# A change to a kernel

A Trainium2 kernel in raw Bass. Each change is traced through the code before it is run; then its result is given, and at the end why.

## The inputs

From the reference program:

~~~python
kernel_name = 'mk_adaln_ffn_d2_seqx_r4_bd82c9'
~~~

The reference program's inputs, by name, type and shape:

~~~text
x: float32 [64, 64, 1024]
cond_128: float32 [64, 128]
fside_S_0: float32 [64]
L0_cond_weight: float32 [64, 16, 9]
L0_cond_c_weight: float32 [64, 128]
L0_ffn_W_base: float32 [1024, 1024]
L0_ffn_b_base: float32 [1024]
L0_ffn_W_router: float32 [8, 1024]
L0_ffn_lora_A: float32 [8, 16, 1024]
L0_ffn_lora_B: float32 [8, 1024, 16]
L1_cond_W0: float32 [128, 128]
L1_cond_b0: float32 [128]
L1_cond_W1: float32 [128, 128]
L1_cond_b1: float32 [128]
L1_cond_W2: float32 [128, 8]
L1_cond_b2: float32 [8]
L1_cond_weight: float32 [8, 64, 64, 1]
L1_cond_bias_k: float32 [8, 64]
L1_ffn_W_base: float32 [1024, 1024]
L1_ffn_b_base: float32 [1024]
L1_ffn_W_gate: float32 [8, 1024]
L1_ffn_W_thr: float32 [1024]
L1_ffn_b_thr: float32 [1]
L1_ffn_A_w: float32 [8, 16, 1024]
L1_ffn_B_w: float32 [8, 1024, 16]
~~~

## The kernel

This version passes the check below.

~~~python
from contextlib import ExitStack
import concourse.bass as bass
from concourse import mybir
F32 = mybir.dt.float32
F16 = mybir.dt.float16
ALU = mybir.AluOpType
ACT = mybir.ActivationFunctionType
AX = mybir.AxisListType
P = 128
NB, CH, L = 64, 64, 1024
D = CH * 2
TILES = NB // 2
KT = L // P
PH = 8
NGRP, CG, TAPS = 4, 16, 9
NNG = 2 * NGRP
BLK = L // PH + 1
BLKP = BLK + 1
EXP, RANK = 8, 16
ER = EXP * RANK
CD, HID, NK = 128, 128, 8
HALF = L // 2
G0W, G1W = ER + EXP, ER + EXP + 1
WROW = 1168
STAGES = 4
S_CONV = 4.0
S_W = 1024.0
S_AGG = 64.0
S_HW = 2.0 / S_W
PSUM0 = 1.0 / (S_CONV * S_W)
PSUM1 = 1.0 / S_W
TINY = 1.1754944e-38
MAX_THR = 0.125
def wait(eng, sem, n):
    if isinstance(n, int) and n <= 0:
        return
    eng.wait_ge(sem, n)
class Step:
    def __init__(self, j, off, known=None):
        self.j, self.off, self.known = j, off, known
    def tile(self, d=0):
        return self.known[self.off + d] if self.known else self.j * 2 + self.off + d
    def pair(self, d=0):
        return self.j + (self.off + d) // 2
    def slot(self, d=0):
        return (self.off + d) % 2
    def there(self, d=0):
        return self.known is not None or 0 <= self.tile(d) < TILES
    def is_tile(self, n, d=0):
        return self.known is None and self.tile(d) == n
def pipeline(eng, body, loop_to, reach):
    for j in (-1, 0, 1):
        for off in (0, 1):
            body(Step(j, off))
    with eng.Fori(2, loop_to) as j:
        known = {n: j * 2 + n for n in range(reach[0], reach[1] + 1)}
        for count in known.values():
            eng.compute_val(count)
        for off in (0, 1):
            body(Step(j, off, known))
    for j in range(loop_to, TILES // 2 + 1):
        for off in (0, 1):
            body(Step(j, off))
def adaln_ffn(nc, x, cond_t, fside, conv_w, w_l0, lora_b0, b_l0, mlp_w, mlp_b2, kern_w, kern_b,
              w_l1, lora_b1, b_l1, b_thr, out):
    with ExitStack() as ctx:
        def sb(name, shape, dt=F32, stack=ctx):
            return stack.enter_context(nc.sbuf_tensor(name, shape, dt))
        def sem(name):
            return ctx.enter_context(nc.semaphore(name))
        w0 = sb("w0", [P, KT, 2, WROW], F16)
        bh = [sb(f"b{i}h", [P, L], F16) for i in range(2)]
        bl = [sb(f"b{i}l", [P, L], F16) for i in range(2)]
        toep_h = sb("toep_h", [P, 2 * PH, CH], F16)
        toep_l = sb("toep_l", [P, 2 * PH, CH], F16)
        ctxb = sb("ctxb", [P, NB * CH])
        aggb = sb("aggb", [P, NB * CH])
        agg_t = sb("agg_t", [P, TILES, CH])
        row16 = sb("row16", [P, 2, CH], F16)
        brow = [sb(f"brow{i}", [P, L]) for i in range(2)]
        ident = sb("ident", [P, P])
        sel = sb("sel", [P, NB], F16)
        tie = sb("tie", [P, EXP, EXP])
        bthr = sb("bthr", [P, 1])
        nthr = sb("nthr", [P, 1])
        x_in = sb("x_in", [P, 2, L])
        xb_all = sb("xb_all", [P, 2 * L])
        xb = xb_all[:, :].rearrange("p (s l) -> p s l", s=2)
        xs = sb("xs", [P, 2, PH, 2, BLKP], F16)
        xp = sb("xp", [P, 2, NNG, 2, BLKP], F16)
        act32 = sb("act32", [P, KT, D])
        yh = sb("yh", [P, KT, D], F16)
        yl = sb("yl", [P, KT, D], F16)
        zh = sb("zh", [P, KT, D], F16)
        zl = sb("zl", [P, KT, D], F16)
        x1 = sb("x1", [P, 2, L])
        x1h = sb("x1h", [P, L], F16)
        x1l = sb("x1l", [P, L], F16)
        aggh = sb("aggh", [P, D], F16)
        aggl = sb("aggl", [P, D], F16)
        stage = sb("stage", [P, STAGES - 1, WROW])
        lg = sb("lg", [P, EXP + 1])
        nmax = sb("nmax", [P, 1])
        ex = sb("ex", [P, EXP])
        dif = sb("dif", [P, EXP, EXP])
        gtm = sb("gtm", [P, EXP, EXP])
        rank = sb("rank", [P, EXP])
        wsel = sb("wsel", [P, EXP])
        wsum = sb("wsum", [P, 2])
        wden = sb("wden", [P, 1])
        winv = sb("winv", [P, 2])
        thr = sb("thr", [P, 1])
        hw = sb("hw", [P, ER])
        hwh = sb("hwh", [P, D], F16)
        hwl = sb("hwl", [P, D], F16)
        with ExitStack() as pre:
            kw = sb("kw", [NK, CH, CH], F32, pre)
            kb = sb("kb", [NK, CH], F32, pre)
            cond = sb("cond", [CD, NB + CH], F32, pre)
            embt, cwt = cond[:, 0:NB], cond[:, NB:NB + CH]
            fsb = sb("fsb", [NB, CH], F32, pre)
            row32 = sb("row32", [NB, 2, CH], F32, pre)
            mlp = sb("mlp", [HID, 2 * HID + NK + 2], F32, pre)
            mw0, mw1, mw2 = mlp[:, 0:HID], mlp[:, HID:2 * HID], mlp[:, 2 * HID:2 * HID + NK]
            mb0, mb1 = (mlp[:, c:c + 1] for c in (2 * HID + NK, 2 * HID + NK + 1))
            mb2 = sb("mb2", [NB, NK], F32, pre)
            h1 = sb("h1", [HID, NB], F32, pre)
            h2 = sb("h2", [HID, NB], F32, pre)
            alg = sb("alg", [NB, NK], F32, pre)
            anm = sb("anm", [NB, 1], F32, pre)
            aex = sb("aex", [NB, NK], F32, pre)
            asum = sb("asum", [NB, 1], F32, pre)
            ainv = sb("ainv", [NB, 1], F32, pre)
            att = sb("att", [NB, NK], F32, pre)
            attt = sb("attt", [NK, NB], F32, pre)
        w1 = sb("w1", [P, KT, 2, WROW], F16)
        toep = x1[:, 0, :].rearrange("p (c o) -> p c o", o=CH)
        acc = [ctx.enter_context(nc.psum_tensor(f"acc{i}", [P, L], F32)) for i in range(2)]
        mix = ctx.enter_context(nc.psum_tensor("mix", [P, L], F32))
        gat = ctx.enter_context(nc.psum_tensor("gat", [P, HALF], F32))
        hwt = ctx.enter_context(nc.psum_tensor("hwt", [P, HALF], F32))
        s_zero = sem("s_zero")
        s_const = sem("s_const")
        s_toep = sem("s_toep")
        s_cond = sem("s_cond")
        s_mlp = sem("s_mlp")
        s_kern = sem("s_kern")
        s_rows = sem("s_rows")
        s_nthr = sem("s_nthr")
        s_toep_h = sem("s_toep_h")
        s_toep_l = sem("s_toep_l")
        s_row_mm = sem("s_row_mm")
        s_row = sem("s_row")
        s_bcast = sem("s_bcast")
        s_bcast_out = sem("s_bcast_out")
        s_mlp_mm = sem("s_mlp_mm")
        s_mlp_act = sem("s_mlp_act")
        s_mlp_dve = sem("s_mlp_dve")
        s_agg = sem("s_agg")
        s_agg_out = sem("s_agg_out")
        s_first = [sem(f"s_first{i}") for i in range(STAGES)]
        s_stage = [sem(f"s_stage{i}") for i in range(STAGES)]
        s_split_h = sem("s_split_h")
        s_split_l = sem("s_split_l")
        s_x = [sem(f"s_xin{i}") for i in range(2)]
        s_xh = sem("s_xh")
        s_xl = sem("s_xl")
        s_xp = [sem(f"s_xp{i}") for i in range(2)]
        s_xb = sem("s_xb")
        s_conv = sem("s_conv")
        s_y32 = sem("s_y32")
        s_yh = sem("s_yh")
        s_yl = sem("s_yl")
        s_g = [sem("s_g0"), sem("s_g1")]
        s_lg = [sem("s_lg0"), sem("s_lg1")]
        s_ex = [sem("s_ex0"), sem("s_ex1")]
        s_dve = sem("s_dve")
        s_hw = [sem("s_hw0"), sem("s_hw1")]
        s_ht = [sem("s_ht0"), sem("s_ht1")]
        s_hth = [sem("s_hth0"), sem("s_hth1")]
        s_htl = [sem("s_htl0"), sem("s_htl1")]
        s_acc = [sem("s_acc0"), sem("s_acc1")]
        s_x1 = sem("s_x1")
        s_x1h = sem("s_x1h")
        s_x1l = sem("s_x1l")
        s_x1b = sem("s_x1b")
        s_aggh = sem("s_aggh")
        s_aggl = sem("s_aggl")
        s_z = sem("s_z")
        s_z32 = sem("s_z32")
        s_zh = sem("s_zh")
        s_zl = sem("s_zl")
        s_o = sem("s_o")
        s_out = [sem(f"s_out{i}") for i in range(2)]
        def weights(src, dst, width):
            return [(src[:, k, :], dst[:, k, 0, 0:width], dst[:, k, 1, 0:width], width) for k in range(KT)]
        lora = [(b, bh[i][:, :], bl[i][:, :], L) for i, b in enumerate((lora_b0, lora_b1))]
        first, second = weights(w_l0, w0, L + G0W), weights(w_l1, w1, L + G1W)
        pieces = first + lora[:1] + second[5:] + lora[1:] + second[:5]
        LAYER0 = KT + 1
        CLEAR = LAYER0 + 4
        slots = [n % STAGES if n < LAYER0 else (n + 1) % (STAGES - 1) for n in range(len(pieces))]
        LAST_IN_XB = max(n for n in range(len(pieces)) if slots[n] == STAGES - 1)
        def staged(n):
            width = pieces[n][3]
            return stage[:, slots[n], 0:width] if slots[n] < STAGES - 1 else xb_all[:, 0:width]
        def landed(eng, n):
            if n < STAGES:
                eng.wait_ge(s_first[n], 16)
            else:
                eng.wait_ge(s_stage[slots[n]], 16 * slots[STAGES:n + 1].count(slots[n]))
        def put_stage(eng, n):
            before = [m for m in range(n) if slots[m] == slots[n]]
            if before:
                eng.wait_ge(s_split_h, before[-1] + 1)
                eng.wait_ge(s_split_l, before[-1] + 1)
            eng.dma_start(staged(n), pieces[n][0]).then_inc((s_stage if before else s_first)[slots[n]], 16)
        def spreads(s):
            return s.is_tile(1) or s.is_tile(2) or s.is_tile(3)
        def by_phase(slot):
            v = x_in[:, slot, :].rearrange("p (b f) -> p f b", f=PH)
            return ((v[:, PH // 2:PH, :], 0, PH // 2, 1), (v[:, 0:PH // 2, :], PH // 2, PH, 0))
        conv_out = mix[:, :].rearrange("p (g c o) -> p g c o", g=NNG, c=PH)
        y_out = act32[:, :, :].rearrange("p c (g o) -> p g c o", g=NNG)
        def row_of(tab, n):
            return tab[:, bass.ds(n * D, D)] if not isinstance(n, int) else tab[:, n * D:(n + 1) * D]
        def agg_of(h, n):
            part = agg_t[h * CH:(h + 1) * CH, bass.ds(n, 1), :] if not isinstance(n, int) else \
                agg_t[h * CH:(h + 1) * CH, n:n + 1, :]
            return part.rearrange("p a o -> p (a o)")
        def rows(ap, n):
            return ap[bass.ds(n * D, D), :] if not isinstance(n, int) else ap[n * D:(n + 1) * D, :]
        block = ctx.enter_context(nc.Block())
        @block.sync
        def _(sp):
            def load_x(slot, n):
                sp.dma_start(x_in[:, slot, :], rows(x, n)).then_inc(s_x[slot], 16)
            sp.dma_start(cond[:, :], cond_t).then_inc(s_cond, 16)
            load_x(0, 0)
            sp.dma_start(x1[:, 0, :], bass.AP(conv_w.tensor, conv_w.offset, [
                [conv_w.shape[1] * CH, CG], [CH, PH], [1, 2 * PH * CH]])).then_inc(s_toep, 16)
            sp.dma_start(fsb[:, :], fside.partition_broadcast(NB)).then_inc(s_cond, 16)
            def body(s):
                if s.there(-2):
                    wait(sp, s_o, s.tile(-1))
                if s.is_tile(-1):
                    for n in (LAYER0, LAYER0 + 1):
                        put_stage(sp, n)
                if s.is_tile(0):
                    for n in (LAYER0 + 3, LAYER0 + 4):
                        put_stage(sp, n)
                if s.known:
                    wait(sp, s_xb, s.tile(2))
                if s.there(2):
                    wait(sp, s_xh, s.tile(3))
                    wait(sp, s_xl, s.tile(3))
                    wait(sp, s_conv, s.tile(1))
                    for g in range(NNG):
                        sp.dma_start(xp[:, s.slot(), g, :, :].rearrange("p h b -> p (h b)"),
                                     xs[g * CG:(g + 1) * CG, s.slot(), :, :, :]
                                     .rearrange("i f h b -> i f (h b)")).then_inc(s_xp[s.slot()], 16)
                if s.is_tile(-2):
                    load_x(1, 1)
                    for n in range(STAGES, LAYER0):
                        put_stage(sp, n)
                if s.is_tile(-1):
                    for n in range(LAYER0 + 2, LAYER0 + 3):
                        put_stage(sp, n)
                if s.is_tile(0):
                    for n in range(LAYER0 + 5, 2 * LAYER0):
                        put_stage(sp, n)
                if s.there(-2):
                    sp.dma_start(rows(out, s.tile(-2)), stage[:, s.slot(), 0:L]).then_inc(s_out[s.slot()], 16)
                if s.there(3) and not s.is_tile(1, 3):
                    if not s.known:
                        wait(sp, s_xb, s.tile(2))
                    load_x(s.slot(3), s.tile(3))
            pipeline(sp, body, TILES // 2 - 2, (-2, 4))
            for p in range(2):
                sp.wait_ge(s_out[p], 16 * TILES // 2)
        @block.gpsimd
        def _(pool):
            for dst, src in ((mlp, mlp_w), (mb2, mlp_b2.partition_broadcast(NB))):
                pool.dma_start(dst[:, :], src).then_inc(s_mlp, 16)
            put_stage(pool, 0)
            nc.gpsimd.memset(sel[:, :], 0.0).then_inc(s_const, 1)
            nc.gpsimd.memset(ident[:, :], 0.0).then_inc(s_const, 1)
            pool.wait_ge(s_const, 2)
            for h in range(2):
                nc.gpsimd.affine_select(out=sel[:, :], in_=sel[:, :], compare_op=ALU.not_equal, fill=1.0,
                                        base=-h * NB, pattern=[[-1, NB]], channel_multiplier=1)\
                    .then_inc(s_const, 1)
                pool.wait_ge(s_const, 3 + h)
            nc.gpsimd.affine_select(out=ident[:, :], in_=ident[:, :], compare_op=ALU.not_equal, fill=1.0,
                                    base=0, pattern=[[-1, P]], channel_multiplier=1).then_inc(s_const, 1)
            for dst, src in ((kb[:, :], kern_b), (kw[:, :, :], kern_w)):
                pool.dma_start(dst, src).then_inc(s_kern, 16)
            for n in range(1, STAGES):
                put_stage(pool, n)
            for dst, src in ((bthr, b_thr), (brow[0], b_l0), (brow[1], b_l1)):
                if dst is brow[0]:
                    pool.wait_ge(s_split_h, 4)
                pool.dma_start(dst[:, :], src.partition_broadcast(P)).then_inc(s_rows, 16)
            nc.gpsimd.memset(tie[:, :, :], 0.0).then_inc(s_const, 1)
            nc.gpsimd.memset(aggh[:, :], 0.0).then_inc(s_const, 1)
            nc.gpsimd.memset(aggl[:, :], 0.0).then_inc(s_const, 1)
            pool.wait_ge(s_const, 6)
            nc.gpsimd.affine_select(out=tie[:, :, :], in_=tie[:, :, :], compare_op=ALU.is_ge, fill=-TINY,
                                    base=0, pattern=[[-1, EXP], [1, EXP]], channel_multiplier=0)\
                .then_inc(s_const, 1)
            def body(s):
                if s.there(0):
                    wait(pool, s_x1, s.tile(1))
                    wait(pool, s_x1h, s.tile(1))
                    wait(pool, s_x1l, s.tile(1))
                    if s.is_tile(0):
                        pool.wait_ge(s_rows, 16 * 3)
                    nc.gpsimd.tensor_tensor(x1[:, s.slot(), :], x1[:, s.slot(), :], brow[1][:, :], ALU.add)\
                        .then_inc(s_x1b, 1)
                if s.there(2):
                    wait(pool, s_x[s.slot()], (s.pair(2) + 1) * 16)
                    wait(pool, s_x1, s.tile(1))
                    if s.is_tile(0, 2):
                        pool.wait_ge(s_rows, 16 * 3)
                        pool.wait_ge(s_split_h, LAST_IN_XB + 1)
                        pool.wait_ge(s_split_l, LAST_IN_XB + 1)
                    nc.gpsimd.tensor_tensor(xb[:, s.slot(), :], x_in[:, s.slot(), :], brow[0][:, :], ALU.add)\
                        .then_inc(s_xb, 1)
            pipeline(pool, body, TILES // 2 - 1, (1, 4))
        @block.scalar
        def _(act):
            def split_high(n):
                if n == CLEAR:
                    act.wait_ge(s_agg, 2)
                landed(act, n)
                nc.scalar.activation(pieces[n][1], staged(n), ACT.Copy, scale=S_W).then_inc(s_split_h, 1)
            def rows_out(n):
                act.wait_ge(s_bcast, n + 1)
                k = n // 2
                nc.scalar.activation((ctxb, aggb)[n % 2][:, k * L:(k + 1) * L], acc[1][:, :], ACT.Copy)\
                    .then_inc(s_bcast_out, 1)
            def agg_out(r):
                act.wait_ge(s_agg, r + 1)
                for q in range(2):
                    for e in range(2):
                        src = acc[1][q * CH:(q + 1) * CH, :].rearrange("p (o b) -> p b o", b=NB)
                        a = nc.scalar.activation(agg_t[e * CH:(e + 1) * CH, :, 32 * r + q:32 * r + 32:2],
                                                 src[:, e:NB:2, :], ACT.Copy)
                a.then_inc(s_agg_out, 1)
            def split_x(s):
                wait(act, s_x[s.slot()], (s.pair(2) + 1) * 16)
                if s.there(0):
                    wait(act, s_xp[s.slot()], (s.pair() + 1) * 16 * NNG)
                for n, (src, f0, f1, b0) in enumerate(by_phase(s.slot())):
                    a = nc.scalar.activation(xs[:, s.slot(), f0:f1, 0, b0:b0 + BLK - 1], src, ACT.Copy)
                a.then_inc(s_xh, 1)
            def prelude():
                act.wait_ge(s_mlp, 16 * 2)
                act.wait_ge(s_mlp_mm, 1)
                nc.scalar.activation(h1[:, :], hwt[:, 0:NB], ACT.Gelu, bias=mb0[:, 0:1]).then_inc(s_mlp_act, 1)
                act.wait_ge(s_toep, 16)
                nc.scalar.activation(toep_h[:, :, :], toep[:, :, :], ACT.Copy, scale=S_CONV).then_inc(s_toep_h, 1)
                act.wait_ge(s_mlp_mm, 2)
                nc.scalar.activation(h2[:, :], gat[:, 0:NB], ACT.Gelu, bias=mb1[:, 0:1]).then_inc(s_mlp_act, 1)
                rows_out(0)
                split_high(0)
                split_high(1)
                act.wait_ge(s_mlp_dve, 2)
                nc.scalar.activation(aex[:, :], alg[:, :], ACT.Exp, bias=anm[:, 0:1], accum_out=asum[:, 0:1])\
                    .then_inc(s_mlp_act, 1)
                for n in range(2, 5):
                    split_high(n)
            def body(s):
                def z_high():
                    wait(act, s_z32, s.tile(0))
                    nc.scalar.activation(zh[:, :, :], act32[:, :, :], ACT.Copy).then_inc(s_zh, 1)
                if s.there(-1) and not s.is_tile(1):
                    z_high()
                if s.there(0):
                    wait(act, s_lg[0], s.tile(1))
                    nc.scalar.activation(ex[:, :], lg[:, 0:EXP], ACT.Exp, bias=nmax[:, 0:1])\
                        .then_inc(s_ex[0], 1)
                if spreads(s):
                    rows_out(2 * s.tile())
                if s.is_tile(1):
                    z_high()
                if s.there(2) and not s.is_tile(1, 2):
                    if s.is_tile(0, 2):
                        act.wait_ge(s_zero, 2)
                    split_x(s)
                if s.is_tile(-2):
                    prelude()
                if s.is_tile(1):
                    for n in range(LAYER0 + 6, LAYER0 + 8):
                        split_high(n)
                if s.there(0):
                    wait(act, s_ht[0], s.tile(1))
                    nc.scalar.activation(hwh[:, :], hwt[:, 0:D], ACT.Copy, scale=S_HW).then_inc(s_hth[0], 1)
                if s.is_tile(1):
                    for n in range(LAYER0 + 8, 2 * LAYER0):
                        split_high(n)
                if s.there(1):
                    wait(act, s_y32, s.tile(2))
                    nc.scalar.activation(yh[:, :, :], act32[:, :, :], ACT.Copy).then_inc(s_yh, 1)
                if spreads(s):
                    rows_out(2 * s.tile() + 1)
                if s.is_tile(-1):
                    split_high(5)
                    split_x(s)
                    split_high(6)
                    rows_out(1)
                    split_high(7)
                    agg_out(0)
                    split_high(8)
                    split_high(9)
                    agg_out(1)
                    split_high(10)
                if s.there(0):
                    if s.is_tile(0):
                        act.wait_ge(s_agg_out, 2)
                        act.wait_ge(s_const, 8)
                    else:
                        wait(act, s_z, s.tile(0))
                    for h in range(2):
                        a = nc.scalar.activation(aggh[h * CH:(h + 1) * CH, h * CH:(h + 1) * CH],
                                                 agg_of(h, s.tile()), ACT.Copy, scale=S_AGG)
                    a.then_inc(s_aggh, 1)
                    wait(act, s_x1, s.tile(1))
                    nc.scalar.activation(x1h[:, :], x1[:, s.slot(), :], ACT.Copy).then_inc(s_x1h, 1)
                if s.is_tile(0):
                    for n in range(LAYER0 + 2, LAYER0 + 6):
                        split_high(n)
                if s.there(-1):
                    wait(act, s_lg[1], s.tile(0))
                    nc.scalar.activation(ex[:, :], lg[:, 0:EXP], ACT.Exp, bias=nmax[:, 0:1],
                                         accum_out=wsum[:, 0:1]).then_inc(s_ex[1], 1)
                    nc.scalar.activation(wsum[:, 1:2], lg[:, EXP:EXP + 1], ACT.Exp, scale=-1.0,
                                         bias=nthr[:, 0:1]).then_inc(s_ex[1], 1)
                    wait(act, s_ht[1], s.tile(0))
                    nc.scalar.activation(hwh[:, :], hwt[:, 0:D], ACT.Copy, scale=S_HW).then_inc(s_hth[1], 1)
            pipeline(act, body, TILES // 2 - 1, (-1, 4))
        @block.vector
        def _(dve):
            def low(dst, full, high, scale, done):
                return nc.vector.scalar_tensor_tensor(out=dst, in0=full, scalar=scale, in1=high,
                                                      op0=ALU.mult, op1=ALU.subtract).then_inc(done, 1)
            def split_low(n):
                dve.wait_ge(s_split_h, n + 1)
                low(pieces[n][2], staged(n), pieces[n][1], S_W, s_split_l)
            def split_rows(n):
                dve.wait_ge(s_row_mm, n + 1)
                src = (gat[0:NB, 128:128 + CH], hwt[0:NB, 128:128 + CH])[n]
                scale = (S_CONV, 1.0)[n]
                if n == 0:
                    dve.wait_ge(s_cond, 16 * 2)
                    nc.vector.tensor_tensor(row32[:, n, :], src, fsb[:, :], ALU.add)\
                        .then_inc(s_row, 1)
                else:
                    nc.vector.tensor_copy(row32[:, n, :], src).then_inc(s_row, 1)
                dve.wait_ge(s_row, 3 * n + 1)
                nc.vector.tensor_scalar(row16[0:NB, n, :], row32[:, n, :], scale, None, ALU.mult)\
                    .then_inc(s_row, 1)
                dve.wait_ge(s_row, 3 * n + 2)
                low(row16[NB:P, n, :], row32[:, n, :], row16[0:NB, n, :], scale, s_row)
            def prelude():
                dve.wait_ge(s_toep_h, 1)
                low(toep_l[:, :, :], toep[:, :, :], toep_h[:, :, :], S_CONV, s_toep_l)
                dve.wait_ge(s_mlp_mm, 3)
                nc.vector.tensor_tensor(alg[:, :], hwt[0:NB, 256:256 + NK], mb2[:, :], ALU.add)\
                    .then_inc(s_mlp_dve, 1)
                dve.wait_ge(s_mlp_dve, 1)
                nc.vector.tensor_reduce(anm[:, :], alg[:, :], AX.X, ALU.max, negate=True).then_inc(s_mlp_dve, 1)
                split_low(0)
                split_low(1)
                dve.wait_ge(s_mlp_act, 3)
                nc.vector.reciprocal(ainv[:, :], asum[:, :]).then_inc(s_mlp_dve, 1)
                dve.wait_ge(s_mlp_dve, 3)
                nc.vector.tensor_scalar(att[:, :], aex[:, :], ainv[:, 0:1], None, ALU.mult).then_inc(s_mlp_dve, 1)
                split_low(2)
                dve.wait_ge(s_mlp_mm, 4)
                nc.vector.tensor_copy(attt[:, :], gat[0:NK, 256:256 + NB]).then_inc(s_mlp_dve, 1)
            def split_x(s):
                wait(dve, s_xh, s.tile(3))
                for src, f0, f1, b0 in by_phase(s.slot()):
                    a = nc.vector.tensor_tensor(xs[:, s.slot(), f0:f1, 1, b0:b0 + BLK - 1], src,
                                                xs[:, s.slot(), f0:f1, 0, b0:b0 + BLK - 1], ALU.subtract)
                a.then_inc(s_xl, 1)
            def y_add(s):
                wait(dve, s_conv, s.tile(2))
                nc.vector.tensor_tensor(
                    y_out, conv_out,
                    row_of(ctxb, s.tile(1)).rearrange("p (g o) -> p g o", g=NNG).unsqueeze(2)
                    .broadcast_to([P, NNG, PH, CG]), ALU.add).then_inc(s_y32, 1)
            DEPTH0, DEPTH1 = 6, 9
            def gate0(s):
                t0 = s.tile() * (DEPTH0 + DEPTH1) - DEPTH1
                if s.is_tile(0):
                    t0 = 0
                wait(dve, s_g[0], s.tile(1))
                nc.vector.tensor_scalar(lg[:, 0:EXP], gat[:, ER:ER + EXP], PSUM0, None, ALU.mult)\
                    .then_inc(s_dve, 1)
                dve.wait_ge(s_dve, t0 + 1)
                nc.vector.tensor_reduce(nmax[:, :], lg[:, 0:EXP], AX.X, ALU.max, negate=True)\
                    .then_inc(s_lg[0], 1)
                wait(dve, s_ex[0], s.tile(1))
                nc.vector.tensor_tensor(dif[:, :, :], ex[:, :].unsqueeze(1).broadcast_to([P, EXP, EXP]),
                                        ex[:, :].unsqueeze(2).broadcast_to([P, EXP, EXP]), ALU.subtract)\
                    .then_inc(s_dve, 1)
                if s.is_tile(0):
                    dve.wait_ge(s_const, 9)
                dve.wait_ge(s_dve, t0 + 2)
                nc.vector.tensor_tensor(gtm[:, :, :], dif[:, :, :], tie[:, :, :], ALU.is_gt).then_inc(s_dve, 1)
                dve.wait_ge(s_dve, t0 + 3)
                nc.vector.tensor_reduce(rank[:, :], gtm[:, :, :], AX.X, ALU.add).then_inc(s_dve, 1)
                dve.wait_ge(s_dve, t0 + 4)
                nc.vector.scalar_tensor_tensor(out=wsel[:, :], in0=rank[:, :], scalar=1.5, in1=ex[:, :],
                                               op0=ALU.is_lt, op1=ALU.mult, accum_out=wden[:, :])\
                    .then_inc(s_dve, 1)
                dve.wait_ge(s_dve, t0 + 5)
                nc.vector.reciprocal(winv[:, 0:1], wden[:, :]).then_inc(s_dve, 1)
                dve.wait_ge(s_dve, t0 + 6)
                weigh(0)
            def weigh(i):
                nc.vector.scalar_tensor_tensor(
                    out=hw[:, :].rearrange("p (e r) -> p e r", e=EXP),
                    in0=gat[:, 0:ER].rearrange("p (e r) -> p e r", e=EXP), scalar=winv[:, 0:1],
                    in1=wsel[:, :].unsqueeze(2).broadcast_to([P, EXP, RANK]),
                    op0=ALU.mult, op1=ALU.mult).then_inc(s_hw[i], 1)
            def gate1(s):
                t0 = s.tile() * (DEPTH0 + DEPTH1) + DEPTH0 - DEPTH1
                if not s.there(0):
                    t0 = TILES * DEPTH0 + s.tile(-1) * DEPTH1
                wait(dve, s_g[1], s.tile(0))
                nc.vector.tensor_scalar(lg[:, :], gat[:, ER:ER + EXP + 1], PSUM1, None, ALU.mult)\
                    .then_inc(s_dve, 1)
                dve.wait_ge(s_dve, t0 + 1)
                nc.vector.tensor_reduce(nmax[:, :], lg[:, 0:EXP], AX.X, ALU.max, negate=True)\
                    .then_inc(s_lg[1], 1)
                wait(dve, s_ex[1], s.tile(0) * 2)
                nc.vector.tensor_scalar(wsum[:, 1:2], wsum[:, 1:2], 1.0, None, ALU.add).then_inc(s_dve, 1)
                dve.wait_ge(s_dve, t0 + 2)
                nc.vector.reciprocal(winv[:, :], wsum[:, :]).then_inc(s_dve, 1)
                dve.wait_ge(s_dve, t0 + 3)
                nc.vector.tensor_scalar(thr[:, :], winv[:, 1:2], MAX_THR, None, ALU.mult).then_inc(s_dve, 1)
                dve.wait_ge(s_dve, t0 + 4)
                nc.vector.tensor_scalar(rank[:, :], ex[:, :], winv[:, 0:1], thr[:, 0:1], ALU.mult,
                                        ALU.subtract).then_inc(s_dve, 1)
                dve.wait_ge(s_dve, t0 + 5)
                nc.vector.tensor_scalar(wsel[:, :], rank[:, :], 0.0, None, ALU.max).then_inc(s_dve, 1)
                dve.wait_ge(s_dve, t0 + 6)
                nc.vector.tensor_reduce(wden[:, :], wsel[:, :], AX.X, ALU.add).then_inc(s_dve, 1)
                dve.wait_ge(s_dve, t0 + 7)
                nc.vector.scalar_tensor_tensor(out=thr[:, :], in0=wden[:, :], scalar=0.0, in1=wden[:, :],
                                               op0=ALU.is_equal, op1=ALU.add).then_inc(s_dve, 1)
                dve.wait_ge(s_dve, t0 + 8)
                nc.vector.reciprocal(winv[:, 0:1], thr[:, :]).then_inc(s_dve, 1)
                dve.wait_ge(s_dve, t0 + 9)
                weigh(1)
            def body(s):
                def z_add():
                    wait(dve, s_z, s.tile(0))
                    if s.there(0):
                        wait(dve, s_yl, s.tile(1))
                    nc.vector.scalar_tensor_tensor(
                        out=act32[:, :, :], in0=mix[:, :].rearrange("p (j n) -> p j n", n=D),
                        scalar=1.0 / S_AGG,
                        in1=row_of(aggb, s.tile(-1)).unsqueeze(1).broadcast_to([P, KT, D]),
                        op0=ALU.mult, op1=ALU.add).then_inc(s_z32, 1)
                if s.there(-1) and not s.is_tile(1):
                    z_add()
                if s.there(-2):
                    wait(dve, s_acc[1], s.tile(-1))
                    wait(dve, s_x1b, s.tile(-1))
                    if s.is_tile(2) or s.is_tile(3):
                        dve.wait_ge(s_split_l, 2 * LAYER0)
                    if s.there(-4):
                        wait(dve, s_out[s.slot()], s.pair(-2) * 16)
                    nc.vector.scalar_tensor_tensor(out=stage[:, s.slot(), 0:L], in0=acc[1][:, :], scalar=PSUM1,
                                                   in1=x1[:, s.slot(), :], op0=ALU.mult, op1=ALU.add)\
                        .then_inc(s_o, 1)
                if s.there(0):
                    gate0(s)
                if s.is_tile(1):
                    z_add()
                if s.there(-1):
                    wait(dve, s_zh, s.tile(0))
                    nc.vector.tensor_tensor(zl[:, :, :], act32[:, :, :], zh[:, :, :], ALU.subtract)\
                        .then_inc(s_zl, 1)
                if s.there(2) and not s.is_tile(1, 2):
                    split_x(s)
                if s.is_tile(-2):
                    prelude()
                if s.is_tile(1):
                    for n in range(LAYER0 + 6, LAYER0 + 8):
                        split_low(n)
                if s.is_tile(0):
                    dve.wait_ge(s_yl, 1)
                    y_add(s)
                if s.there(0):
                    wait(dve, s_hth[0], s.tile(1))
                    low(hwl[:, :], hwt[:, 0:D], hwh[:, :], S_HW, s_htl[0])
                if s.is_tile(1):
                    for n in range(LAYER0 + 8, 2 * LAYER0):
                        split_low(n)
                if s.there(1):
                    if s.is_tile(-1):
                        dve.wait_ge(s_bcast_out, 1)
                    if not s.is_tile(0):
                        wait(dve, s_zl, s.tile(0))
                        y_add(s)
                    if s.is_tile(-1):
                        split_rows(1)
                        split_low(3)
                    wait(dve, s_yh, s.tile(2))
                    nc.vector.tensor_tensor(yl[:, :, :], act32[:, :, :], yh[:, :, :], ALU.subtract)\
                        .then_inc(s_yl, 1)
                if s.is_tile(-1):
                    split_low(4)
                    split_low(5)
                    split_x(s)
                    for n in range(6, LAYER0 + 2):
                        split_low(n)
                        if n == LAYER0 - 1:
                            dve.wait_ge(s_rows, 16 * 3)
                            nc.vector.tensor_scalar(nthr[:, :], bthr[:, :], -1.0, None, ALU.mult)\
                                .then_inc(s_nthr, 1)
                if s.there(0):
                    wait(dve, s_acc[0], s.tile(1))
                    wait(dve, s_xb, s.tile(1))
                    wait(dve, s_o, s.tile(-1))
                    if s.is_tile(0):
                        dve.wait_ge(s_toep_l, 1)
                    nc.vector.scalar_tensor_tensor(out=x1[:, s.slot(), :], in0=acc[0][:, :], scalar=PSUM0,
                                                   in1=xb[:, s.slot(), :], op0=ALU.mult, op1=ALU.add)\
                        .then_inc(s_x1, 1)
                    wait(dve, s_aggh, s.tile(1))
                    for h in range(2):
                        a = nc.vector.scalar_tensor_tensor(
                            out=aggl[h * CH:(h + 1) * CH, h * CH:(h + 1) * CH], in0=agg_of(h, s.tile()),
                            scalar=S_AGG, in1=aggh[h * CH:(h + 1) * CH, h * CH:(h + 1) * CH],
                            op0=ALU.mult, op1=ALU.subtract)
                    a.then_inc(s_aggl, 1)
                    wait(dve, s_x1h, s.tile(1))
                    nc.vector.tensor_tensor(x1l[:, :], x1[:, s.slot(), :], x1h[:, :], ALU.subtract)\
                        .then_inc(s_x1l, 1)
                if s.is_tile(0):
                    for n in range(LAYER0 + 2, LAYER0 + 6):
                        split_low(n)
                if s.there(-1):
                    gate1(s)
                    wait(dve, s_hth[1], s.tile(0))
                    low(hwl[:, :], hwt[:, 0:D], hwh[:, :], S_HW, s_htl[1])
            for b0, b1 in ((0, 1), (BLK - 1, BLKP)):
                nc.vector.memset(xs[:, :, :, :, b0:b1], 0.0).then_inc(s_zero, 1)
            split_rows(0)
            pipeline(dve, body, TILES // 2 - 1, (-1, 4))
        @block.tensor
        def _(pe):
            def gates(i, ah, al, width, k):
                for n, (a, w) in enumerate(((ah, 0), (ah, 1), (al, 0))):
                    m = nc.tensor.matmul(gat[:, 0:width], a[:, k, :], (w0, w1)[i][:, k, w, :][:, L:L + width],
                                         start=(k == 0 and n == 0), stop=(k == KT - 1 and n == 2))
                return m
            def base(i, ah, al, k):
                for n, (a, w) in enumerate(((ah, 0), (ah, 1), (al, 0))):
                    for h in range(2):
                        nc.tensor.matmul(acc[i][:, h * HALF:(h + 1) * HALF], a[:, k, :],
                                         (w0, w1)[i][:, k, w, :][:, h * HALF:(h + 1) * HALF],
                                         start=(k == 0 and n == 0), stop=False)
            def lora_b(i):
                for n, (a, w) in enumerate(((hwh, bh[i]), (hwh, bl[i]), (hwl, bh[i]))):
                    for h in range(2):
                        m = nc.tensor.matmul(acc[i][:, h * HALF:(h + 1) * HALF], a[:, :],
                                             w[:, h * HALF:(h + 1) * HALF], start=False, stop=(n == 2))
                m.then_inc(s_acc[i], 1)
            def turn_hw(i):
                nc.tensor.transpose(hwt[:, 0:D], hw[:, :], ident[:, :]).then_inc(s_ht[i], 1)
            def conv(s):
                for g in range(NNG):
                    c0 = (g % NGRP) * CG
                    for n, (part, band) in enumerate(((0, toep_h), (0, toep_l), (1, toep_h))):
                        for b in range(2):
                            m = nc.tensor.matmul(mix[:, g * P:(g + 1) * P],
                                                 xp[:, s.slot(1), g, part, b:b + P],
                                                 band[:, PH * b:PH * (b + 1), c0:c0 + CG],
                                                 start=(n == 0 and b == 0), stop=(n == 2 and b == 1))
                m.then_inc(s_conv, 1)
            def mixing():
                for j in range(KT):
                    for n, (a, w) in enumerate(((x1h, aggh), (x1h, aggl), (x1l, aggh))):
                        m = nc.tensor.matmul(mix[:, j * D:(j + 1) * D], a[:, j * P:(j + 1) * P], w[:, :],
                                             start=(n == 0), stop=(n == 2))
                m.then_inc(s_z, 1)
            def spread(n):
                if n >= 1:
                    pe.wait_ge(s_bcast_out, n)
                if n == 1:
                    pe.wait_ge(s_row, 6)
                if n == 2:
                    pe.wait_ge(s_agg_out, 2)
                if n in (4, 6):
                    pe.wait_ge(s_o, n // 2 - 1)
                for b in range(16):
                    k = 16 * (n // 2) + b
                    m = nc.tensor.matmul(acc[1][:, b * CH:(b + 1) * CH],
                                         sel[:, k:k + 1].broadcast_to([P, P]), row16[:, n % 2, :],
                                         start=True, stop=True)
                m.then_inc(s_bcast, 1)
            def next_conv(s):
                wait(pe, s_xp[s.slot(1)], (s.pair(1) + 1) * 16 * NNG)
                wait(pe, s_z32, s.tile(0))
                conv(s)
            def mix_channels(s, d=0):
                wait(pe, s_x1h, s.tile(1 + d))
                wait(pe, s_x1l, s.tile(1 + d))
                wait(pe, s_aggl, s.tile(1 + d))
                if s.there(1):
                    wait(pe, s_y32, s.tile(2 + d))
                mixing()
            def prelude():
                pe.wait_ge(s_cond, 16 * 2)
                nc.tensor.matmul(gat[0:NB, 128:128 + CH], embt[:, :], cwt[:, :], start=True, stop=True)\
                    .then_inc(s_row_mm, 1)
                pe.wait_ge(s_mlp, 16 * 2)
                nc.tensor.matmul(hwt[:, 0:NB], mw0[:, :], embt[:, :], start=True, stop=True).then_inc(s_mlp_mm, 1)
                pe.wait_ge(s_row, 3)
                pe.wait_ge(s_const, 5)
                pe.wait_ge(s_mlp_act, 1)
                nc.tensor.matmul(gat[:, 0:NB], mw1[:, :], h1[:, :], start=True, stop=True).then_inc(s_mlp_mm, 1)
                spread(0)
                pe.wait_ge(s_mlp_act, 2)
                nc.tensor.matmul(hwt[0:NB, 256:256 + NK], h2[:, :], mw2[:, :], start=True, stop=True)\
                    .then_inc(s_mlp_mm, 1)
            def attention():
                pe.wait_ge(s_mlp_dve, 4)
                nc.tensor.transpose(gat[0:NK, 256:256 + NB], att[:, :], ident[0:NB, 0:NB]).then_inc(s_mlp_mm, 1)
            def bias_rows():
                pe.wait_ge(s_mlp_dve, 5)
                pe.wait_ge(s_kern, 16 * 2)
                nc.tensor.matmul(hwt[0:NB, 128:128 + CH], attt[:, :], kb[:, :], start=True, stop=True)\
                    .then_inc(s_row_mm, 1)
            def aggregate(r):
                if r == 0:
                    pe.wait_ge(s_bcast_out, 2)
                else:
                    pe.wait_ge(s_agg_out, r)
                for o in range(16):
                    c = 32 * r + 2 * o
                    m = nc.tensor.matmul(acc[1][:, o * NB:(o + 1) * NB],
                                         kw[:, c:c + 2, :].rearrange("k a i -> k (a i)"), attt[:, :],
                                         start=True, stop=True)
                m.then_inc(s_agg, 1)
            def body(s):
                if s.is_tile(-1):
                    prelude()
                    attention()
                if s.there(0):
                    wait(pe, s_yh, s.tile(1))
                    wait(pe, s_yl, s.tile(1))
                    if s.is_tile(0):
                        for k in range(KT):
                            pe.wait_ge(s_split_h, k + 1)
                            pe.wait_ge(s_split_l, k + 1)
                            m = gates(0, yh, yl, G0W, k)
                            if k < 4:
                                base(0, yh, yl, k)
                            if k == 1:
                                spread(1)
                            if k in (2, 3):
                                aggregate(k - 2)
                        m.then_inc(s_g[0], 1)
                        for k in range(4, KT):
                            if k == 6:
                                next_conv(s)
                            base(0, yh, yl, k)
                        pe.wait_ge(s_split_l, LAYER0)
                    else:
                        for k in range(KT):
                            m = gates(0, yh, yl, G0W, k)
                        m.then_inc(s_g[0], 1)
                        if spreads(s):
                            spread(2 * s.tile())
                        if s.is_tile(1):
                            mix_channels(s, -1)
                        for k in range(KT):
                            base(0, yh, yl, k)
                    wait(pe, s_hw[0], s.tile(1))
                    turn_hw(0)
                if s.there(1) and not s.is_tile(0):
                    if s.is_tile(0, 1):
                        pe.wait_ge(s_toep_l, 1)
                    next_conv(s)
                if s.is_tile(-1):
                    bias_rows()
                if spreads(s):
                    spread(2 * s.tile() + 1)
                if s.there(0):
                    wait(pe, s_hth[0], s.tile(1))
                    wait(pe, s_htl[0], s.tile(1))
                    lora_b(0)
                if s.there(-1):
                    wait(pe, s_zh, s.tile(0))
                    wait(pe, s_zl, s.tile(0))
                    if s.is_tile(0, -1):
                        pe.wait_ge(s_split_l, 2 * LAYER0)
                    wait(pe, s_o, s.tile(-1))
                    if spreads(s):
                        pe.wait_ge(s_bcast_out, 2 * s.tile() + 2)
                    for k in range(KT):
                        m = gates(1, zh, zl, G1W, k)
                    m.then_inc(s_g[1], 1)
                    for k in range(KT):
                        base(1, zh, zl, k)
                    wait(pe, s_hw[1], s.tile(0))
                    turn_hw(1)
                if s.there(0) and not s.is_tile(0):
                    mix_channels(s)
                if s.there(-1):
                    wait(pe, s_hth[1], s.tile(0))
                    wait(pe, s_htl[1], s.tile(0))
                    lora_b(1)
            pipeline(pe, body, TILES // 2 - 1, (-1, 3))
def kernel(**inputs):
    import numpy as _np
    import concourse.bacc as _bacc
    from concourse import mybir as _mybir
    from concourse.bass_utils import run_bass_kernel_spmd as _run
    a = {k: _np.asarray(v) for k, v in inputs.items()}
    w0 = _np.concatenate([a["L0_ffn_W_base"], a["L0_ffn_lora_A"].reshape(ER, L), a["L0_ffn_W_router"]])
    w1 = _np.concatenate([a["L1_ffn_W_base"], a["L1_ffn_A_w"].reshape(ER, L), a["L1_ffn_W_gate"],
                          a["L1_ffn_W_thr"].reshape(1, L)])
    args = [
        ("x", a["x"].reshape(NB * CH, L)),
        ("cond_t", _np.concatenate([a["cond_128"].T, a["L0_cond_c_weight"].T], axis=1)),
        ("fside", a["fside_S_0"]),
        ("conv_w", _np.pad(a["L0_cond_weight"].transpose(1, 2, 0), ((0, 0), (PH - 1, PH - 1), (0, 0)))),
        ("w_l0", w0.reshape(L + G0W, P, PH)[:, :, ::-1].transpose(1, 2, 0)),
        ("lora_b0", a["L0_ffn_lora_B"].transpose(0, 2, 1).reshape(ER, L)),
        ("b_l0", a["L0_ffn_b_base"]),
        ("mlp_w", _np.concatenate([a["L1_cond_W0"], a["L1_cond_W1"], a["L1_cond_W2"],
                                   a["L1_cond_b0"][:, None], a["L1_cond_b1"][:, None]], axis=1)),
        ("mlp_b2", a["L1_cond_b2"]),
        ("kern_w", a["L1_cond_weight"].reshape(NK, CH, CH)),
        ("kern_b", a["L1_cond_bias_k"]),
        ("w_l1", w1.reshape(L + G1W, KT, P).transpose(2, 1, 0)),
        ("lora_b1", a["L1_ffn_B_w"].transpose(0, 2, 1).reshape(ER, L)),
        ("b_l1", a["L1_ffn_b_base"]),
        ("b_thr", a["L1_ffn_b_thr"]),
    ]
    nc = _bacc.Bacc("TRN2", target_bir_lowering=False, num_devices=1)
    arrays, aps = {}, {}
    for name, v in args:
        v = _np.ascontiguousarray(v)
        arrays[f"{name}_dram"] = v
        aps[name] = nc.dram_tensor(f"{name}_dram", v.shape, _mybir.dt.from_np(v.dtype), kind="ExternalInput").ap()
    aps["out"] = nc.dram_tensor("out_dram", (NB * CH, L), _mybir.dt.float32, kind="ExternalOutput").ap()
    adaln_ffn(nc, **aps)
    r = _run(nc, [arrays], core_ids=[0])
    return r.results[0]["out_dram"].reshape(NB, CH, L)
~~~

## The check

Each version is built for the chip and then run in the instruction-level simulator with its race detector on. The run must end, and the outputs must be finite and agree with the reference within bounds. A version can fail by a data race, a semaphore race, a deadlock, NaN or inf, wrong values, a read of memory that it has not written, or a refusal by the build. The simulator fills memory that was never written with NaN and refuses most reads of bytes that still belong to an earlier tile.

## Change 1, to the kernel above

~~~diff
--- before.py
+++ after.py
@@ -247,7 +247,7 @@
                     for n in (LAYER0, LAYER0 + 1):
                         put_stage(sp, n)
                 if s.is_tile(0):
-                    for n in (LAYER0 + 3, LAYER0 + 4):
+                    for n in range(LAYER0 + 3, LAYER0 + 6):
                         put_stage(sp, n)
                 if s.known:
                     wait(sp, s_xb, s.tile(2))
@@ -264,17 +264,16 @@
                     for n in range(STAGES, LAYER0):
                         put_stage(sp, n)
                 if s.is_tile(-1):
-                    for n in range(LAYER0 + 2, LAYER0 + 3):
-                        put_stage(sp, n)
-                if s.is_tile(0):
-                    for n in range(LAYER0 + 5, 2 * LAYER0):
-                        put_stage(sp, n)
+                    put_stage(sp, LAYER0 + 2)
                 if s.there(-2):
                     sp.dma_start(rows(out, s.tile(-2)), stage[:, s.slot(), 0:L]).then_inc(s_out[s.slot()], 16)
                 if s.there(3) and not s.is_tile(1, 3):
                     if not s.known:
                         wait(sp, s_xb, s.tile(2))
                     load_x(s.slot(3), s.tile(3))
+                if s.is_tile(0):
+                    for n in range(LAYER0 + 6, 2 * LAYER0):
+                        put_stage(sp, n)
             pipeline(sp, body, TILES // 2 - 2, (-2, 4))
             for p in range(2):
                 sp.wait_ge(s_out[p], 16 * TILES // 2)
@@ -351,7 +350,7 @@
                 wait(act, s_x[s.slot()], (s.pair(2) + 1) * 16)
                 if s.there(0):
                     wait(act, s_xp[s.slot()], (s.pair() + 1) * 16 * NNG)
-                for n, (src, f0, f1, b0) in enumerate(by_phase(s.slot())):
+                for src, f0, f1, b0 in by_phase(s.slot()):
                     a = nc.scalar.activation(xs[:, s.slot(), f0:f1, 0, b0:b0 + BLK - 1], src, ACT.Copy)
                 a.then_inc(s_xh, 1)
             def prelude():
@@ -382,23 +381,21 @@
                         .then_inc(s_ex[0], 1)
                 if spreads(s):
                     rows_out(2 * s.tile())
+                if s.is_tile(0):
+                    split_high(LAYER0 + 2)
                 if s.is_tile(1):
                     z_high()
-                if s.there(2) and not s.is_tile(1, 2):
-                    if s.is_tile(0, 2):
-                        act.wait_ge(s_zero, 2)
+                    for n in range(LAYER0 + 6, LAYER0 + 8):
+                        split_high(n)
+                if s.there(2) and not s.is_tile(0, 2) and not s.is_tile(1, 2):
                     split_x(s)
                 if s.is_tile(-2):
                     prelude()
                 if s.is_tile(1):
-                    for n in range(LAYER0 + 6, LAYER0 + 8):
-                        split_high(n)
+                    split_high(LAYER0 + 8)
                 if s.there(0):
                     wait(act, s_ht[0], s.tile(1))
                     nc.scalar.activation(hwh[:, :], hwt[:, 0:D], ACT.Copy, scale=S_HW).then_inc(s_hth[0], 1)
-                if s.is_tile(1):
-                    for n in range(LAYER0 + 8, 2 * LAYER0):
-                        split_high(n)
                 if s.there(1):
                     wait(act, s_y32, s.tile(2))
                     nc.scalar.activation(yh[:, :, :], act32[:, :, :], ACT.Copy).then_inc(s_yh, 1)
@@ -428,7 +425,7 @@
                     wait(act, s_x1, s.tile(1))
                     nc.scalar.activation(x1h[:, :], x1[:, s.slot(), :], ACT.Copy).then_inc(s_x1h, 1)
                 if s.is_tile(0):
-                    for n in range(LAYER0 + 2, LAYER0 + 6):
+                    for n in range(LAYER0 + 3, LAYER0 + 6):
                         split_high(n)
                 if s.there(-1):
                     wait(act, s_lg[1], s.tile(0))
@@ -580,28 +577,30 @@
                         .then_inc(s_o, 1)
                 if s.there(0):
                     gate0(s)
+                if s.is_tile(0):
+                    split_low(LAYER0 + 2)
                 if s.is_tile(1):
                     z_add()
                 if s.there(-1):
                     wait(dve, s_zh, s.tile(0))
                     nc.vector.tensor_tensor(zl[:, :, :], act32[:, :, :], zh[:, :, :], ALU.subtract)\
                         .then_inc(s_zl, 1)
+                if s.is_tile(1):
+                    for n in range(LAYER0 + 6, LAYER0 + 8):
+                        split_low(n)
                 if s.there(2) and not s.is_tile(1, 2):
                     split_x(s)
                 if s.is_tile(-2):
+                    split_rows(0)
                     prelude()
                 if s.is_tile(1):
-                    for n in range(LAYER0 + 6, LAYER0 + 8):
-                        split_low(n)
+                    split_low(LAYER0 + 8)
                 if s.is_tile(0):
                     dve.wait_ge(s_yl, 1)
                     y_add(s)
                 if s.there(0):
                     wait(dve, s_hth[0], s.tile(1))
                     low(hwl[:, :], hwt[:, 0:D], hwh[:, :], S_HW, s_htl[0])
-                if s.is_tile(1):
-                    for n in range(LAYER0 + 8, 2 * LAYER0):
-                        split_low(n)
                 if s.there(1):
                     if s.is_tile(-1):
                         dve.wait_ge(s_bcast_out, 1)
@@ -610,13 +609,12 @@
                         y_add(s)
                     if s.is_tile(-1):
                         split_rows(1)
-                        split_low(3)
                     wait(dve, s_yh, s.tile(2))
                     nc.vector.tensor_tensor(yl[:, :, :], act32[:, :, :], yh[:, :, :], ALU.subtract)\
                         .then_inc(s_yl, 1)
                 if s.is_tile(-1):
-                    split_low(4)
-                    split_low(5)
+                    for n in range(3, 6):
+                        split_low(n)
                     split_x(s)
                     for n in range(6, LAYER0 + 2):
                         split_low(n)
@@ -644,7 +642,7 @@
                     nc.vector.tensor_tensor(x1l[:, :], x1[:, s.slot(), :], x1h[:, :], ALU.subtract)\
                         .then_inc(s_x1l, 1)
                 if s.is_tile(0):
-                    for n in range(LAYER0 + 2, LAYER0 + 6):
+                    for n in range(LAYER0 + 3, LAYER0 + 6):
                         split_low(n)
                 if s.there(-1):
                     gate1(s)
@@ -652,7 +650,11 @@
                     low(hwl[:, :], hwt[:, 0:D], hwh[:, :], S_HW, s_htl[1])
             for b0, b1 in ((0, 1), (BLK - 1, BLKP)):
                 nc.vector.memset(xs[:, :, :, :, b0:b1], 0.0).then_inc(s_zero, 1)
-            split_rows(0)
+            dve.wait_ge(s_zero, 2)
+            dve.wait_ge(s_x[0], 16)
+            for src, f0, f1, b0 in by_phase(0):
+                a = nc.vector.tensor_copy(xs[:, 0, f0:f1, 0, b0:b0 + BLK - 1], src)
+            a.then_inc(s_xh, 1)
             pipeline(dve, body, TILES // 2 - 1, (-1, 4))
         @block.tensor
         def _(pe):
@@ -781,8 +783,10 @@
                         if spreads(s):
                             spread(2 * s.tile())
                         if s.is_tile(1):
-                            mix_channels(s, -1)
+                            pe.wait_ge(s_x1, 1)
                         for k in range(KT):
+                            if s.is_tile(1) and k == 2:
+                                mix_channels(s, -1)
                             base(0, yh, yl, k)
                     wait(pe, s_hw[0], s.tile(1))
                     turn_hw(0)
~~~

### Trace

1. Hunks in order.
- SP, `is_tile(0)`, early: puts 12, 13 and now 14, before the xp DMAs.
- SP, `is_tile(-1)`: put 11, same meaning. Puts 15..17 move behind `load_x` of tile 3.
- ACT `split_x`: drops an unused index.
- ACT body: `split_high(11)` moves up behind the first exp of step 0. Pieces 15, 16 go before `split_x` in step 1, with 17 after it. ACT no longer splits tile 0, and its `s_zero` wait is gone.
- DVE: `split_low` is moved to match. `split_rows(0)` now follows `split_x` of tile 0, and `split_low(3)` comes after the first yl.
- DVE opening: waits `s_zero` and `s_x[0]`, copies x tile 0 into xs slot 0 and increments `s_xh`.
- PE, tile 1: `mix_channels(s, -1)` moves inside the base loop at k == 2, with `pe.wait_ge(s_x1, 1)` ahead of the loop.

2. Numbers. KT = 8, LAYER0 = 9, 18 pieces, CLEAR = 13. Pieces 9, 10, 11 are w1 rows 5, 6, 7; 12 is lora1; 13..17 are w1 rows 0..4. Stage slots from 9 on are 1, 2, 0, 1, 2, 0, 1, 2, 0. `put_stage` waits for both split counts at: 9→6, 10→7, 11→9, 12→10, 13→11, 14→12, 15→13, 16→14, 17→15.

3. `s_xh` now has two producers. Can ACT's increment for tile 1 meet the wait for tile 0? ACT reaches its first `split_x` in step -1, after the prelude's `act.wait_ge(s_mlp_dve, 2)`. DVE makes those increments after its step -2 `wait(dve, s_xh, s.tile(3))`, which is s_xh >= 1. At that point only DVE has incremented it, so 1 always means the copy and ACT's increment to 2 is ordered after it. SP's wait for 1 is also unambiguous.

4. The lost `s_zero` wait. The memsets touch xs columns 0 and 128..129 in both slots. ACT writes slot 1 at columns 1..128 for f 0..3 and 0..127 for f 4..7, so columns 0 and 128 overlap. The chain is: memsets, `dve.wait_ge(s_zero, 2)`, later `s_mlp_dve` increments, ACT's wait for 2, then the slot 1 write. Slot 0 is written by DVE itself after the wait. SP reads borders only after s_xh and s_xl. All of these are ordered.

5. New copy operands. `by_phase(0)` gives [P, 4, 128] fp32 from x_in, and the destination is [P, 4, 128] fp16 in SBUF, which is legal on VectorE. Its source landed through `dve.wait_ge(s_x[0], 16)`. The low part is computed after the s_xh wait, which matters because the Trainium skill's VectorE page says a same-engine read-after-write is not safe without a wait. That wait is there. The reload of x_in slot 0 (tile 2, SP step -1) follows s_xh >= 2 and s_xl >= 2.

6. Does DVE's new opening block the start? `s_x[0]` comes from SP's second DMA, which waits on nothing. DVE then splits x and runs `split_rows(0)`, needing row_mm 1 (PE prelude, s_cond only) and s_cond 32. PE's `s_row` 3 follows, then gat is overwritten; DVE has read gat by then. ACT needs only s_mlp, mlp_mm 1 and s_toep before DVE's prelude. No cycle appears.

7. `split_low(3)` later. SP's put 7 waits for low count 4, now behind `s_yh` >= 1. ACT's yh needs y32 1, then conv 1, then xp[0] 128, and SP issues that xp group before puts 4..8. ACT's prelude reaches `split_high(4)`, whose piece needs only counts of 1. `split_rows(1)` needs bias_rows, fed by mlp_dve 5 and s_kern. ACT's `split_high(7)` comes after yh, so the order closes.

8. Piece 11 earlier. SP put 11 in step -1 waits for 9 splits. ACT's piece 8 needs agg 1 from PE step 0, and PE's `aggregate(0)` there waits for bcast_out 2, reached earlier. ACT step 0 then has exp, landed(11) = 48 on s_stage[0], split. DVE: gate0, `split_low(11)` after split_h 12, then `split_x`. Is w1 row 7 still covered by prelude tensors? They total roughly 20 KiB, with kw 16384 bytes, and row 7 starts at 7 × 4672 = 32704. There is no overlap, so being before `act.wait_ge(s_agg, 2)` is harmless.

9. SP step 0. Put 14 waits for counts of 12, reached after gate0 of tile 0. Gate0 depends on PE's gates for tile 0, whose inputs need no later SP action. The xp group for tile 2 waits s_xh 3, s_xl 3, conv 1; ACT's split of tile 2 needs s_x[0] 32 (step -1) and xp[0] 128. `load_x` of tile 3 goes into slot 1 after s_xb 2, with tile 1 split already covered by the waits for 3. Puts 15..17 need 13, 14, 15, all reached at the end of step 0 from pieces 12..14, which landed through the early puts. landed(14) = 64 cannot be confused with piece 11, as put 14 follows split 11.

10. Step 1. ACT: exp, rows_out(2), z_high, 15, 16, tile 3, 17, hwh. DVE: gate0, z_add, zl, 15, 16, tile 3, 17, hwl. The orders match, every piece was issued before SP's step 1, and x tile 3 is loaded with s_x[1] 32. Counts run 0..17 without a gap on both engines. Pieces 15..17 write w1 rows 2..4 after CLEAR's wait. Output staging at steps 2 and 3 waits `s_split_l` 18.

11. PE at tile 1. Base k = 0 overwrites acc[0], which DVE reads for x1 of tile 0; `pe.wait_ge(s_x1, 1)` closes that, waits met before the first base. Mixing at k = 2 has x1h 1, x1l 1, aggl 1, y32 2, so mix has been read by y_add. Do its start flags break acc[0]'s open groups? The skill's PSUM page limits `first_mm` clearing to the output's own 2 KiB bank; mix and acc[0] are separate two-bank tensors.

12. Who waits for that mixing? ACT z_high → z_add → s_z 1 → PE. Before it PE has sent s_g[0] 2 and spread(2), and waits in spread(2) only for bcast_out 2 and agg_out 2. Its later wait s_hw[0] 2 comes from gate0, ahead of z_add on DVE. yh and yl for tile 1 stay until conv 3, issued after all base matmuls. The next conv waits s_z32 1. No deadlock or overwrite is found.

13. Weighing. No fault follows from the printed lines. The riskiest new access is ACT's slot 1 write over the memset columns without its own s_zero wait, closed by `act.wait_ge(s_mlp_dve, 2)` behind `dve.wait_ge(s_zero, 2)` and the s_xh wait. A small doubt remains over the two-engine `s_xh`. The forecast is a pass.

Verdict before the run: it passes the check (chance of passing: 88 in 100).

### Result

The version passed the check.

## Why change 1 passed

A near version failed with a data race:

~~~text
PsumBankConflict: PSUM bank conflict (core 0): PE WRITE(acc0) and the earlier DVE READ(acc0) both use PSUM bank 0, partitions 0-31, and nothing orders them: the earlier instruction is DVE instruction #49 and engine PE is only synchronized with DVE instructions through #48.
[cut]
~~~

From that version to this one:

~~~diff
--- before.py
+++ after.py
@@ -783,4 +783,6 @@
                         if spreads(s):
                             spread(2 * s.tile())
+                        if s.is_tile(1):
+                            pe.wait_ge(s_x1, 1)
                         for k in range(KT):
                             if s.is_tile(1) and k == 2:
~~~

The likeliest place to break is PE's step for tile 1. `mix_channels(s, -1)` used to stand ahead of the base loop. Its `wait(pe, s_x1h, s.tile(1 + d))`, a wait for 1, also proved that DVE had finished building x1 of tile 0 out of `acc[0]`. The change moves the call to `k == 2`, after `base(0, yh, yl, 0)` has written both halves of `acc[0]` with `start=True`.

The line that keeps this right is `pe.wait_ge(s_x1, 1)` ahead of the loop. DVE's `in0=acc[0][:, :]` instruction itself carries `.then_inc(s_x1, 1)`, so a value of 1 means that the read is complete. The near version differs only in lacking this wait, and its message reports PE WRITE(acc0) against an earlier DVE READ(acc0) in bank 0, ordered only through DVE #48 while the read is #49. The message does not print the instruction, but `in0=acc[0][:, :]` is the only VectorE read of `acc[0]` in the code, so that read is the x1 instruction.

The rule comes from the message, and the skill's PSUM page agrees: two engines on one bank and quadrant need a semaphore between them. The mixing keeps its own waits at `k == 2`, and `mix` and `acc[0]` lie in different banks.

On a chip. No chip run of this version is shown, and a pass in the simulator leaves that open.

The trace in hindsight. The forecast was right. Step 11 decided it: it asks what base k = 0 overwrites and closes the hazard with `pe.wait_ge(s_x1, 1)`, the line that the near version lacks. Step 13 calls ACT's slot 1 write the riskiest access, whereas the near run failed at `acc[0]`; its chain through `act.wait_ge(s_mlp_dve, 2)` does hold. The pass settles, for the checker, its doubt about `s_xh` with two producers. No step rested on left-out lines.

To carry over. When a call that contains semaphore waits moves later past matmuls with `start=True`, list what each wait also protected, and check that the first write to each PSUM tensor still follows the completion of its last reader on another engine.
